# A change to a kernel

A Trainium2 kernel in raw Bass. Each change is traced through the code before it is run; then its result is given, and at the end why.

## The inputs

From the reference program:

~~~python
kernel_name = 'mk_seq_preln_d1_jaxref_r8_f9bb3d'
_drawn_inputs = setup_inputs
def setup_inputs(seed: int=0):
    np.random.seed(seed)
    _w = jnp.asarray
    def _L0_attn_setup():
        import jax, jax.numpy as jnp
        import numpy as np
        B, T, D, W = (2, 1024, 256, 128)
        PAD = -1.0
        key = jax.random.key(seed)
        k1, k2, k3 = jax.random.split(key, 3)
        x = jax.random.normal(k1, (B, T, D), jnp.float32)
        w_attn = jax.random.normal(k2, (3 * D, D), jnp.float32) * 0.02
        w_o = jax.random.normal(k3, (D, D), jnp.float32) * 0.02
        return {'x': x, 'w_attn': w_attn, 'w_o': w_o}
    _L0_attn_in = _L0_attn_setup()
    def _L0_ffn_setup():
        import jax, jax.numpy as jnp
        import numpy as np
        EPS = 1e-08
        def _quantize(w):
            gamma = jnp.mean(jnp.abs(w))
            return jnp.clip(jnp.round(w / (gamma + EPS)), -1.0, 1.0)
        def _bitlinear(x, w):
            return jnp.matmul(x, _quantize(w).T)
        key = jax.random.key(seed)
        k1, k2, k3, k4 = jax.random.split(key, 4)
        d, h = (256, 704)
        x = jax.random.normal(k1, (4, 256, d), dtype=jnp.float32)
        w1 = jax.random.normal(k2, (h, d), dtype=jnp.float32)
        w2 = jax.random.normal(k3, (h, d), dtype=jnp.float32)
        w3 = jax.random.normal(k4, (d, h), dtype=jnp.float32)
        return {'x': x, 'w1': w1, 'w2': w2, 'w3': w3}
    _L0_ffn_in = _L0_ffn_setup()
    _d = {'L0_attn_x': _L0_attn_in['x'], 'L0_attn_w_attn': _L0_attn_in['w_attn'], 'L0_attn_w_o': _L0_attn_in['w_o'], 'L0_ffn_w1': _L0_ffn_in['w1'], 'L0_ffn_w2': _L0_ffn_in['w2'], 'L0_ffn_w3': _L0_ffn_in['w3']}
    _x0 = _d['L0_attn_x']
    _d['L0_attn_x'] = jax.random.normal(jax.random.fold_in(jax.random.key(seed), 1), (8, 512, 256), dtype=_x0.dtype)
    del _x0
    return _d
def setup_inputs(seed=0):
    import zlib
    import numpy as np
    out = dict(_drawn_inputs(seed))
    spreads = {}
    factors = {'L0_attn_w_attn': 8.0, 'L0_attn_w_o': 8.0}
    for name, (base, spread) in spreads.items():
        noise = np.random.default_rng([zlib.crc32(name.encode()), seed]).standard_normal(out[name].shape)
        drawn = base * np.exp(spread * noise) if base else spread * noise
        out[name] = jnp.asarray(drawn.astype(out[name].dtype))
    for name, factor in factors.items():
        out[name] = (out[name] * factor).astype(out[name].dtype)
    return out
~~~

## The kernel

This version passes the check below. Parts that the changes do not touch are left out, as marked.

~~~python
from contextlib import ExitStack
import concourse.bass as bass
from concourse import mybir
P = 128
F32 = mybir.dt.float32
F32R = mybir.dt.float32r
BF16 = mybir.dt.bfloat16
ALU = mybir.AluOpType
ACT = mybir.ActivationFunctionType
AX_X = mybir.AxisListType.X
LN_EPS = 1e-5
QUANT_EPS = 1e-8
BIG = 3.4028234663852886e38
ZT, UV, SC, YA, XT, X2T = range(6)
A_USES = 12
FIRST_TURNS = {(0, XT): 0, (0, ZT): 2, (0, UV): 4, (1, XT): 6, (0, SC): 8, (1, ZT): 10, (0, YA): 12, (1, UV): 14,
               (0, X2T): 16}
FIRST_HIGHS = {(0, XT): 0, (0, ZT): 2, (0, UV): 4, (1, XT): 6, (1, ZT): 8, (1, UV): 10, (0, X2T): 12}
def turn_of(b, stage, last):
    if isinstance(b, int) and (b, stage) in FIRST_TURNS:
        return FIRST_TURNS[b, stage]
    if stage == XT:
        return b * A_USES - 2
    if stage == X2T:
        return b * A_USES + (10 if isinstance(b, int) and b == last else 12)
    return b * A_USES + 2 + 2 * stage
def highs_of(b, stage, last):
    if isinstance(b, int) and (b, stage) in FIRST_HIGHS:
# ... lines 29 to 34 left out
def build(nc, x, w_attn, w_o, w1, w2, w3, out):
    B, T, D = x.shape
    H = w1.shape[0]
    NB = T // P
    KD = D // P
    HC = H // P
    TAIL = H - HC * P
    assert NB == 4 and KD == 2 and TAIL == 64 and T == 512
    XB = NB * D
    NCH = 2 * HC + 1
    NU = HC + 1
    PS = 2
    WINDOW = float(P)
    x_dram = x.rearrange("b (j p) d -> p b j d", p=P)
    out_dram = out.rearrange("b (j p) d -> p b j d", p=P)
    with ExitStack() as ctx:
        def sb(name, shape, dt=F32):
            return ctx.enter_context(nc.sbuf_tensor(name, shape, dt))
        def bank(name):
            return ctx.enter_context(nc.psum_tensor(name, [P, 512], F32))
        def sem(name):
            return ctx.enter_context(nc.semaphore(name))
# ... lines 57 to 60 left out
        w12_n = sb("w12_n", [P, NCH, D])
# ... lines 62 to 64 left out
        above12, below12 = sb("above12", [P, NCH, D], BF16), sb("below12", [P, NCH, D], BF16)
# ... lines 66 to 71 left out
        thr, nthr = sb("thr", [P, 4]), sb("nthr", [P, 4])
        ident = sb("ident", [P, P])
        ident_bf, nident_bf = sb("ident_bf", [P, P], BF16), sb("nident_bf", [P, P], BF16)
        ones = sb("ones", [P, P])
        neg_half = sb("neg_half", [P, NB])
        cap01 = sb("cap01", [P, 2, 2, P])
        cap23 = sb("cap23", [P, 3, P])
        stats1, stats2 = sb("stats1", [P, NB, 6]), sb("stats2", [P, NB, 6])
        mv1, mv2 = sb("mv1", [P, NB, 2]), sb("mv2", [P, NB, 2])
        veps1, veps2 = sb("veps1", [P, NB]), sb("veps2", [P, NB])
        rstd1, rstd2 = sb("rstd1", [P, NB]), sb("rstd2", [P, NB])
        xn1, xn2 = sb("xn1", [P, NB, D]), sb("xn2", [P, NB, D])
# ... lines 84 to 92 left out
        hid_hi, hid_lo = sb("hid_hi", [P, HC, T], F32R), sb("hid_lo", [P, HC, T], F32R)
        tail_hi = sb("tail_hi", [TAIL, T], F32R)
        tail_st = sb("tail_st", [P, T], F32R)
        a_bank = [bank("a_bank0"), bank("a_bank1")]
        up_bank = [[bank(f"up{r}_{g}") for g in range(2)] for r in range(2)]
        d_bank = [bank("d_bank0"), bank("d_bank1")]
        prep_bank = [up_bank[0][0], up_bank[0][1], up_bank[1][0], up_bank[1][1]]
        x_loaded = sem("x_loaded")
        wat_loaded, wo_loaded, wv_loaded = sem("wat_loaded"), sem("wo_loaded"), sem("wv_loaded")
        w1_loaded, w2_loaded, w3_loaded = sem("w1_loaded"), sem("w2_loaded"), sem("w3_loaded")
        zeroed, consts_ready, caps_ready = sem("zeroed"), sem("consts_ready"), sem("caps_ready")
        comp_full = sem("comp_full")
        comp_hi, comp_done = sem("comp_hi"), sem("comp_done")
        wo_turned = sem("wo_turned")
        part_zeroed, part_ready = sem("part_zeroed"), sem("part_ready")
        total_ready, thr_ready = sem("total_ready"), sem("thr_ready")
        ternary_ready, below3_ready = sem("ternary_ready"), sem("below3_ready")
        tails_ready = sem("tails_ready")
        prep_full, prep_drained = sem("prep_full"), sem("prep_drained")
        stats1_done, mv1_ready, veps1_ready, rstd1_ready, xn1_ready = (
            sem("stats1_done"), sem("mv1_ready"), sem("veps1_ready"), sem("rstd1_ready"), sem("xn1_ready"))
        stats2_done, mv2_ready, veps2_ready, rstd2_ready, xn2_ready = (
            sem("stats2_done"), sem("mv2_ready"), sem("veps2_ready"), sem("rstd2_ready"), sem("xn2_ready"))
# ... lines 116 to 122 left out
        d_full, out_ready = sem("d_full"), sem("out_ready")
        stored = sem("stored")
        waits_alone = sem("waits_alone")
        block = ctx.enter_context(nc.Block())
        def wait_alone(eng, what, count):
            eng.wait_ge(what, count)
            eng.sem_inc(waits_alone, 1)
        nb12 = KD * NCH
        FILLS12 = [(0, 4), (NCH + 1, NCH + HC)] + [(4, 8), (8, 12)] + [(NCH + HC, NCH + HC + 4), (NCH + HC + 4, nb12)]
        N_FILLS = len(FILLS12) + KD * (HC + 1) // 4
        def fill_range(n):
            lo = 4 * (n - len(FILLS12))
            return FILLS12[n] if n < len(FILLS12) else (lo, lo + 4)
        def prep_bank_of(n):
            return prep_bank[n % 4] if n < len(FILLS12) else d_bank[(n - len(FILLS12)) % 2]
        def ternary_blocks(n):
            lo, hi = fill_range(n)
            if n < len(FILLS12):
                return [(above12[:, c, k * P:(k + 1) * P], below12[:, c, k * P:(k + 1) * P])
                        for k, c in (divmod(i, NCH) for i in range(lo, hi))]
            return [(above3[:, k, c * P:(c + 1) * P], below3[:, k, c * P:(c + 1) * P])
                    for c, k in (divmod(i, KD) for i in range(lo, hi))]
        def bank_of(b, stage, h):
            if isinstance(b, int) and (b, stage) == (1, XT):
                return prep_bank[2 + h]
            if isinstance(b, int) and (b, stage) == (0, X2T):
                return d_bank[h]
            return a_bank[h]
        def xT_of(b):
            return (x2T_hi, x2T_lo) if isinstance(b, int) and b == 0 else (xT_hi, xT_lo)
        def low_of(n):
            if n < HC:
                return hid_lo[:, n, :], hid[:, n % 2, :], hid_hi[:, n, :]
            return tail_st[0:TAIL, :], hid[0:TAIL, n % 2, :], tail_hi[0:TAIL, :]
        def xblk(b, j, n=1):
            return xs[:, bass.ds(b * XB + j * D, n * D)]
        @block.sync
        def _(sp):
            sp.dma_start(xblk(0, 0, NB).rearrange("p (j d) -> p j d", j=NB), x_dram[:, 0]).then_inc(x_loaded, 16)
            sp.wait_ge(x_loaded, 16)
            sp.dma_start(w12_n[:, 0:HC, :], w1[0:HC * P, :].rearrange("(c p) d -> p c d", p=P)).then_inc(w1_loaded, 16)
            sp.dma_start(w12_n[TAIL:P, 2 * HC, :], w1[HC * P:H, :]).then_inc(w1_loaded, 16)
            sp.dma_start(xblk(1, 0, NB).rearrange("p (j d) -> p j d", j=NB), x_dram[:, 1]).then_inc(x_loaded, 16)
            sp.dma_start(w12_n[:, HC:2 * HC, :], w2[0:HC * P, :].rearrange("(c p) d -> p c d", p=P)).then_inc(w2_loaded, 16)
            sp.dma_start(w12_n[0:TAIL, 2 * HC, :], w2[HC * P:H, :]).then_inc(w2_loaded, 16)
            sp.dma_start(w3_n[:, :, :], w3.rearrange("(c p) h -> p c h", p=P)).then_inc(w3_loaded, 16)
            with sp.Fori(2, B) as i:
                sp.wait_ge(x_loaded, 16 * i)
                dst = xs[:, bass.ds(i * XB, XB)].rearrange("p (j d) -> p j d", j=NB)
                src = x_dram[:, bass.ds(i, 1)].rearrange("p o j d -> p (o j) d")
                sp.dma_start(dst, src).then_inc(x_loaded, 16)
            with sp.Fori(0, B) as i:
                sp.wait_ge(out_ready, 2 * i + 2)
                dst = out_dram[:, bass.ds(i, 1)].rearrange("p o j d -> p (o j) d")
                src = xs[:, bass.ds(i * XB, XB)].rearrange("p (j d) -> p j d", j=NB)
                sp.dma_start(dst, src).then_inc(stored, 16)
            sp.wait_ge(stored, 16 * B)
        @block.tensor
        def _(pe):
            def a_take(b, stage, h, need=None):
                if isinstance(b, int) and (b, stage) in ((1, XT), (0, X2T)):
                    return bank_of(b, stage, h)
                if isinstance(b, int) and (b, stage) == (0, SC):
                    drained = turn_of(b, UV, B - 1) + h + 1
                    pe.wait_ge(a_drained, drained)
                    return a_bank[h]
                drained = turn_of(b, stage, B - 1) + h - 1
                if need is not None:
                    b0 = b if isinstance(b, int) else 3
                    if turn_of(b0, need, B - 1) + 2 > turn_of(b0, stage, B - 1) + h - 1:
                        drained = turn_of(b, need, B - 1) + 2
                if not (isinstance(drained, int) and drained <= 0):
                    pe.wait_ge(a_drained, drained)
                return a_bank[h]
            def turn(b, stage, xn, xn_ready):
                for k in range(KD):
                    bk = a_take(b, stage, k)
                    for j in range(NB):
                        if k == 0:
                            pe.wait_ge(xn_ready, b * NB + j + 1)
                        last = pe.transpose(bk[:, j * P:(j + 1) * P], xn[:, j, k * P:(k + 1) * P], ident[:, :])
                    last.then_inc(a_full, 1)
            def three(out_ap, terms):
                n = len(terms) * 3
                at = 0
                for lh, ll, rh, rl in terms:
                    for l, r in ((lh, rh), (lh, rl), (ll, rh)):
                        last = pe.matmul(out_ap, l, r, start=(at == 0), stop=(at == n - 1))
                        at += 1
                return last
            def z_products(b):
                x_hi, x_lo = xT_of(b)
                for m in range(KD):
                    bk = a_take(b, ZT, m, need=XT)
                    ms = slice(m * P, (m + 1) * P)
                    three(bk[:, :], [(m_hi[:, k, ms], m_lo[:, k, ms], x_hi[:, k, :], x_lo[:, k, :])
                                     for k in range(KD)]).then_inc(a_full, 1)
            def u_products(b):
                x_hi, x_lo = xT_of(b)
                for h in range(2):
                    bk = a_take(b, UV, h)
                    for j in (2 * h, 2 * h + 1):
                        js = slice(j * P, (j + 1) * P)
                        last = three(bk[:, (j % 2) * D:(j % 2 + 1) * D],
                                     [(x_hi[:, k, js], x_lo[:, k, js], wvo_hi[:, k, :], wvo_lo[:, k, :])
                                      for k in range(KD)])
                    last.then_inc(a_full, 1)
# ... lines 230 to 239 left out
            AT = {(0, 0): (0, 0), (0, 1): (0, P), (1, 1): (0, 2 * P), (1, 2): (0, 3 * P),
# ... lines 241 to 247 left out
                        for j in ([i - 1] if i else []) + [i]:
                            g, c = AT[(j, i)]
                            terms.append((at_hi[:, g, c:c + P], at_lo[:, g, c:c + P], u_hi[:, j, :], u_lo[:, j, :]))
                        last = three(bk[:, (i % 2) * D:(i % 2 + 1) * D], terms)
                    last.then_inc(a_full, 1)
            def up(b, n):
                if n == 0:
                    pe.wait_ge(a_drained, turn_of(b, X2T, B - 1) + 2)
                if not (isinstance(b, int) and b == 0 and n < 2):
                    pe.wait_ge(hid_ready, b * NU + n - 1)
                chunks = [n, HC + n] if n < HC else [2 * HC]
                for g, c in enumerate(chunks):
                    at = 0
# ... lines 261 to 265 left out
                last.then_inc(up_full, 1)
            def down(b, n, tokens=range(NB)):
                if isinstance(b, int) and b == B - 1 and n >= NU - 2:
                    pe.wait_ge(hid_lo_last, n - (NU - 2) + 1)
                else:
                    pe.wait_ge(hid_lo_ready, b * NU + n + 1)
                if n == HC:
                    pe.wait_ge(hid_hi_ready, b * (NU + 1) + NU + 1)
                for j in tokens:
                    if n == 0 and j % 2 == 0 and not (isinstance(b, int) and b == 0):
                        pe.wait_ge(out_ready, b * 2 + j // 2 - 1)
                    js = slice(j * P, (j + 1) * P)
                    parts = [hid_hi[:, n, js], hid_lo[:, n, js]] if n < HC else [tail_st[:, js]]
                    for q, part in enumerate(parts):
                        last = pe.matmul(d_bank[j // 2][:, (j % 2) * D:(j % 2 + 1) * D], part, w3T[:, n, :],
                                         start=(n == 0 and j % 2 == 0 and q == 0), stop=(n == NU - 1 and q == len(parts) - 1),
                                         skip_group_check=True)
                    if n == NU - 1 and j % 2 == 1:
                        last.then_inc(d_full, 1)
            def turn_ternary(ns):
                for n in ns:
                    if n >= 4:
                        pe.wait_ge(prep_drained, n - 3 if n < len(FILLS12) + 2 else n - 1)
                    for q, (hi, lo) in enumerate(ternary_blocks(n)):
                        o = prep_bank_of(n)[:, q * P:(q + 1) * P]
                        pe.matmul(o, hi, ident_bf[:, :], start=True, stop=False)
                        last = pe.matmul(o, lo, nident_bf[:, :], start=False, stop=True)
                    last.then_inc(prep_full, 1)
            def compose(bk, lhs, rhs):
                for k in range(KD):
                    for c in range(KD):
                        last = pe.matmul(bk[:, k * D:(k + 1) * D], lhs(c)[:, k * P:(k + 1) * P], rhs(c),
                                         start=(c == 0), stop=(c == KD - 1))
                last.then_inc(comp_full, 1)
            def abs_sum(w):
                c0, c1 = w * PS, (w + 1) * PS
                pe.wait_ge(part_ready, c1)
                pe.matmul(d_bank[1][:, c0:c1], ones[:, :], abs_part[:, c0:c1], start=True, stop=True).then_inc(comp_full, 1)
            pe.wait_ge(zeroed, 3)
            for _ in range(20):
                pe.matmul(prep_bank[0][:, 0:P], ones[:, :], ones[:, :], start=True, stop=True)
            pe.wait_ge(wat_loaded, 16)
            compose(d_bank[0], lambda c: wat[:, c, :], lambda c: wat[:, KD + c, :])
            pe.wait_ge(consts_ready, 1)
            pe.wait_ge(wo_loaded, 16)
            for e in range(KD):
                for c in range(KD):
# ... lines 313 to 322 left out
            pe.wait_ge(comp_done, 2)
            u_products(0)
            turn(1, XT, xn1, xn1_ready)
            abs_sum(1)
            scores(0)
            z_products(1)
            attend(0)
            abs_sum(2)
            u_products(1)
            pe.wait_ge(consts_ready, 3)
            pe.wait_ge(ternary_ready, 2)
            turn_ternary((0, 1))
            pe.wait_ge(ternary_ready, 4)
            turn_ternary((2,))
            pe.wait_ge(total_ready, 3)
            turn(0, X2T, xn2, xn2_ready)
            pe.wait_ge(tails_ready, 2)
            turn_ternary(range(3, len(FILLS12)))
            pe.wait_ge(prep_drained, len(FILLS12))
            def step(a, f, ahead, begun=False):
                if not begun:
                    z_products(a)
                up(f, 0)
                if not begun:
                    u_products(a)
                if begun:
                    pe.wait_ge(ternary_ready, 6)
                    pe.wait_ge(below3_ready, 2)
                    turn_ternary((len(FILLS12), len(FILLS12) + 1))
                up(f, 1)
                if begun:
                    turn_ternary((len(FILLS12) + 2,))
                up(f, 2)
                scores(a)
                up(f, 3)
                up(f, 4)
                attend(a)
                if begun:
                    pe.wait_ge(prep_drained, N_FILLS)
                down(f, 0)
                up(f, 5)
                if ahead:
                    turn(a + 1, XT, xn1, xn1_ready)
                down(f, 1)
                down(f, 2)
                down(f, 3)
                turn(a, X2T, xn2, xn2_ready)
                down(f, 4)
                down(f, 5)
            step(1, 0, True, begun=True)
            with pe.Fori(2, B - 1) as i:
                step(i, i - 1, True)
            step(B - 1, B - 2, False)
            last = B - 1
# ... lines 377 to 387 left out
        def _(act):
            def high_pair(b, stage, dst, halves=range(2)):
                for h in halves:
                    act.wait_ge(a_full, turn_of(b, stage, B - 1) + h + 1)
                    act.activation(dst(h), bank_of(b, stage, h)[:, :], ACT.Copy).then_inc(a_hi, 1)
            def x_high(b):
                high_pair(b, XT, lambda k: xT_of(b)[0][:, k, :])
            def z_high(b):
                high_pair(b, ZT, lambda m: z_hi[:, m, :])
            def u_high(b, halves=range(2)):
                high_pair(b, UV, lambda h: u_hi[:, 2 * h:2 * h + 2, :].rearrange("p j d -> p (j d)"), halves)
            def x2_high(b):
                high_pair(b, X2T, lambda k: x2T_hi[:, k, :])
            def squares(b, h):
                cols = slice(0, 512) if h == 0 else slice(P, 512)
                act.wait_ge(a_drained, turn_of(b, SC, B - 1) + h + 1)
                if not (isinstance(b, int) and b == 0):
                    act.wait_ge(at_lo_ready, b * 2 + h - 1)
                act.activation(sc_sq[:, h, cols], sc_pos[:, h, cols], ACT.Square, scale=1.0 / WINDOW).then_inc(sq_ready, 1)
                act.activation(at_hi[:, h, cols], sc_pos[:, h, cols], ACT.Square, scale=1.0 / WINDOW).then_inc(at_hi_ready, 1)
# ... lines 408 to 416 left out
            def hid_high(b, n):
                act.wait_ge(hid_ready, b * NU + n + 1)
                if n < HC:
                    act.activation(hid_hi[:, n, :], hid[:, n % 2, :], ACT.Copy).then_inc(hid_hi_ready, 1)
                else:
                    act.activation(tail_hi[0:TAIL, :], hid[0:TAIL, n % 2, :], ACT.Copy).then_inc(hid_hi_ready, 1)
            def tail_stack(b):
                act.activation(tail_st[TAIL:P, :], hid[0:TAIL, HC % 2, :], ACT.Copy).then_inc(hid_hi_ready, 1)
            def drain_ternary(ns):
                for n in ns:
                    act.wait_ge(prep_full, n + 1)
                    lo, hi = fill_range(n)
                    dst = w12T[:, :, :, :].rearrange("p k c q -> p (k c q)") if n < len(FILLS12) else \
                        w3T[:, :, :].rearrange("p c d -> p (c d)")
                    act.activation(dst[:, lo * P:hi * P], prep_bank_of(n)[:, 0:(hi - lo) * P], ACT.Copy)\
                       .then_inc(prep_drained, 1)
            def abs_sums(col, c, n, rows):
                act.activation(above12[rows, c:c + n, :].rearrange("p c d -> p (c d)"),
                               w12_n[rows, c:c + n, :].rearrange("p c d -> p (c d)"), ACT.Abs,
                               accum_out=abs_part[rows, col:col + 1]).then_inc(part_ready, 1)
            act.dma_start(wat[:, 0:2 * KD, :], w_attn[0:2 * D, :].rearrange("(c p) d -> p c d", p=P)).then_inc(wat_loaded, 16)
# ... lines 438 to 440 left out
            act.wait_ge(comp_full, 1)
            act.activation(m_hi[:, :, :].rearrange("p k d -> p (k d)"), d_bank[0][:, :], ACT.Copy).then_inc(comp_hi, 1)
            act.wait_ge(comp_full, 2)
            act.activation(woT[:, :, :].rearrange("p k d -> p (k d)"), d_bank[1][:, :], ACT.Copy).then_inc(wo_turned, 1)
            x_high(0)
            act.wait_ge(part_zeroed, 1)
            act.wait_ge(w1_loaded, 32)
            abs_sums(0, 0, HC, slice(0, P))
            act.wait_ge(comp_full, 3)
            act.activation(wvo_hi[:, :, :].rearrange("p k d -> p (k d)"), d_bank[0][:, :], ACT.Copy).then_inc(comp_hi, 1)
            abs_sums(1, 2 * HC, 1, slice(TAIL, P))
            z_high(0)
# ... lines 453 to 455 left out
            abs_sums(PS + 1, 2 * HC, 1, slice(0, TAIL))
            u_high(0, (1,))
            x_high(1)
            squares(0, 0)
            squares(0, 1)
            z_high(1)
            act.wait_ge(w3_loaded, 16)
            for k in range(KD):
                act.activation(above3[:, k, 0:H], w3_n[:, k, :], ACT.Abs, accum_out=abs_part[:, 2 * PS + k:2 * PS + k + 1])\
                   .then_inc(part_ready, 1)
            u_high(1)
            drain_ternary((0, 1))
            x2_high(0)
            drain_ternary(range(2, len(FILLS12)))
            def step(a, f, ahead, begun=False):
                if not begun:
                    z_high(a)
                gates(f, 0)
                if not begun:
                    u_high(a, (0,))
                hid_high(f, 0)
                if not begun:
                    u_high(a, (1,))
                if begun:
                    drain_ternary((len(FILLS12), len(FILLS12) + 1))
                for n in (1, 2):
                    gates(f, n)
                    hid_high(f, n)
                    if begun and n == 1:
                        drain_ternary((len(FILLS12) + 2,))
                squares(a, 0)
                squares(a, 1)
                for n in (3, 4):
                    gates(f, n)
                    hid_high(f, n)
                gates(f, 5)
                if ahead:
                    x_high(a + 1)
                hid_high(f, 5)
                tail_stack(f)
                x2_high(a)
# ... lines 497 to 510 left out
        def _(dve):
            def block_stats(b, stats, stats_done, blocks=range(NB)):
                for j in blocks:
                    dve.bn_stats(stats[:, j, :], xblk(b, j)).then_inc(stats_done, 1)
            def moments(b, stats, stats_done, mv, mv_ready, blocks=range(NB)):
                wait_alone(dve, stats_done, b * NB + blocks[-1] + 1)
                for j in blocks:
                    dve.bn_aggr(mv[:, j, :], stats[:, j, :]).then_inc(mv_ready, 1)
            def normalise(b, mv, rstd, rstd_ready, xn, xn_ready, blocks=range(NB), pieces=1):
                dve.wait_ge(rstd_ready, b * pieces + blocks[0] * pieces // NB + 1)
                for j in blocks:
                    dve.tensor_scalar(xn[:, j, :], xblk(b, j), mv[:, j, 0:1], rstd[:, j:j + 1],
                                      ALU.subtract, ALU.mult).then_inc(xn_ready, 1)
            def low(b, stage, h, hi, dst):
                dve.wait_ge(a_hi, highs_of(b, stage, B - 1) + h + 1)
                dve.tensor_tensor(dst, bank_of(b, stage, h)[:, :], hi.bitcast(F32), ALU.subtract).then_inc(a_drained, 1)
            def x_low(b):
                for k in range(KD):
                    low(b, XT, k, xT_of(b)[0][:, k, :], xT_of(b)[1][:, k, :])
            def z_low(b, chunks=range(KD)):
                for m in chunks:
                    low(b, ZT, m, z_hi[:, m, :], z_lo[:, m, :])
            def u_low(b, halves=range(2)):
                for h in halves:
                    hs = slice(2 * h, 2 * h + 2)
                    low(b, UV, h, u_hi[:, hs, :].rearrange("p j d -> p (j d)"),
                        u_lo[:, hs, :].rearrange("p j d -> p (j d)"))
            def x2_low(b):
                for k in range(KD):
                    low(b, X2T, k, x2T_hi[:, k, :], x2T_lo[:, k, :])
            def mask(b, h):
                dve.wait_ge(a_full, turn_of(b, SC, B - 1) + h + 1)
                if not (isinstance(b, int) and b == 0):
                    dve.wait_ge(at_hi_ready, b * 2 + h - 1)
                cap = cap01[:, :, :, :].rearrange("p a c q -> p (a c q)") if h == 0 else \
                    cap23[:, :, :].rearrange("p a q -> p (a q)")
                cols = slice(0, 512) if h == 0 else slice(P, 512)
                dve.scalar_tensor_tensor(out=sc_pos[:, h, cols], in0=a_bank[h][:, cols], scalar=0.0, in1=cap,
                                         op0=ALU.max, op1=ALU.min).then_inc(a_drained, 1)
            def add_attention(b):
                for h in range(2):
                    dve.wait_ge(a_full, turn_of(b, YA, B - 1) + h + 1)
                    dve.tensor_tensor(xblk(b, 2 * h, 2), a_bank[h][:, :], xblk(b, 2 * h, 2), ALU.add).then_inc(a_drained, 1)
                    if h == 1:
                        moments(b, stats2, stats2_done, mv2, mv2_ready, (0, 1))
                    wait_alone(dve, a_drained, turn_of(b, YA, B - 1) + h + 1)
                    block_stats(b, stats2, stats2_done, (2 * h, 2 * h + 1))
                moments(b, stats2, stats2_done, mv2, mv2_ready, (2, 3))
            def hidden(b, n):
                dve.wait_ge(gate_ready, b * NU + n + 1)
                if not (isinstance(b, int) and b == 0 and n < 2):
                    dve.wait_ge(hid_lo_ready, b * NU + n - 1)
                if n == HC % 2 and not (isinstance(b, int) and b == 0):
                    dve.wait_ge(hid_hi_ready, b * (NU + 1))
                rows = slice(0, P) if n < HC else slice(0, TAIL)
                dve.tensor_tensor(hid[rows, n % 2, :], up_bank[n % 2][1 if n < HC else 0][rows, :], gate[rows, n % 2, :],
                                  ALU.mult).then_inc(hid_ready, 1)
            def add_ffn(b):
                for h in range(2):
                    dve.wait_ge(d_full, b * 2 + h + 1)
                    dve.tensor_tensor(xblk(b, 2 * h, 2), d_bank[h][:, :], xblk(b, 2 * h, 2), ALU.add).then_inc(out_ready, 1)
            dve.memset(abs_part[:, :], 0.0).then_inc(part_zeroed, 1)
            dve.wait_ge(x_loaded, 16)
            block_stats(0, stats1, stats1_done)
            moments(0, stats1, stats1_done, mv1, mv1_ready)
            normalise(0, mv1, rstd1, rstd1_ready, xn1, xn1_ready)
            dve.wait_ge(comp_hi, 1)
            dve.tensor_tensor(m_lo[:, :, :].rearrange("p k d -> p (k d)"), d_bank[0][:, :],
                              m_hi[:, :, :].rearrange("p k d -> p (k d)").bitcast(F32), ALU.subtract).then_inc(comp_done, 1)
            x_low(0)
            dve.wait_ge(x_loaded, 32)
            block_stats(1, stats1, stats1_done)
            moments(1, stats1, stats1_done, mv1, mv1_ready)
            dve.wait_ge(comp_hi, 2)
            dve.tensor_tensor(wvo_lo[:, :, :].rearrange("p k d -> p (k d)"), d_bank[0][:, :],
                              wvo_hi[:, :, :].rearrange("p k d -> p (k d)").bitcast(F32), ALU.subtract).then_inc(comp_done, 1)
            def thresholds(w, tail_rows=None):
                dve.wait_ge(comp_full, 4 + w)
                dve.tensor_reduce(abs_total[:, w:w + 1], d_bank[1][:, w * PS:(w + 1) * PS], AX_X, ALU.add)\
                   .then_inc(total_ready, 1)
                dve.wait_ge(total_ready, w + 1)
                half_mean, half_eps = 0.5 / (H * D), 0.5 * QUANT_EPS
                for t, sign in ((thr, 1.0), (nthr, -1.0)):
                    for rows, c in [(slice(0, P), w)] + ([(tail_rows, 3)] if tail_rows else []):
                        dve.tensor_scalar(t[rows, c:c + 1], abs_total[rows, w:w + 1], sign * half_mean, sign * half_eps,
                                          ALU.mult, ALU.add).then_inc(thr_ready, 1)
            def compare(out, src, t, c, op):
                dve.tensor_scalar(out, src, t[:, c:c + 1], None, op).then_inc(ternary_ready, 1)
            z_low(0, (0,))
            thresholds(0, slice(TAIL, P))
            z_low(0, (1,))
            normalise(1, mv1, rstd1, rstd1_ready, xn1, xn1_ready)
            u_low(0, (0,))
            dve.wait_ge(thr_ready, 4)
            compare(above12[:, 0:HC, :], w12_n[:, 0:HC, :], thr, 0, ALU.is_gt)
            u_low(0, (1,))
            x_low(1)
            thresholds(1, slice(0, TAIL))
            compare(below12[:, 0:HC, :], w12_n[:, 0:HC, :], nthr, 0, ALU.is_lt)
            dve.wait_ge(caps_ready, 4)
            mask(0, 0)
            dve.wait_ge(thr_ready, 8)
            compare(above12[:, HC:2 * HC, :], w12_n[:, HC:2 * HC, :], thr, 1, ALU.is_gt)
            mask(0, 1)
            z_low(1, (0,))
            compare(below12[:, HC:2 * HC, :], w12_n[:, HC:2 * HC, :], nthr, 1, ALU.is_lt)
            z_low(1, (1,))
            add_attention(0)
            thresholds(2)
            normalise(0, mv2, rstd2, rstd2_ready, xn2, xn2_ready, (0, 1), 2)
            normalise(0, mv2, rstd2, rstd2_ready, xn2, xn2_ready, (2, 3), 2)
            u_low(1)
            x2_low(0)
            dve.wait_ge(thr_ready, 10)
            compare(above3[:, :, 0:H], w3_n[:, :, :], thr, 2, ALU.is_gt)
            compare(above3[:, :, H:H3], w3_n[:, :, HC * P:H], thr, 2, ALU.is_gt)
            def step(a, f, ahead, begun=False):
                if not begun:
                    z_low(a)
                hidden(f, 0)
                if ahead:
                    wait_alone(dve, x_loaded, 16 * a + 32)
                    block_stats(a + 1, stats1, stats1_done)
                    moments(a + 1, stats1, stats1_done, mv1, mv1_ready)
                if not begun:
                    u_low(a)
                hidden(f, 1)
                if ahead:
                    normalise(a + 1, mv1, rstd1, rstd1_ready, xn1, xn1_ready)
                hidden(f, 2)
                mask(a, 0)
                mask(a, 1)
                hidden(f, 3)
                hidden(f, 4)
                add_attention(a)
                normalise(a, mv2, rstd2, rstd2_ready, xn2, xn2_ready, (0, 1), 2)
                hidden(f, 5)
                normalise(a, mv2, rstd2, rstd2_ready, xn2, xn2_ready, (2, 3), 2)
                if ahead:
                    x_low(a + 1)
                x2_low(a)
                add_ffn(f)
            step(1, 0, True, begun=True)
            with dve.Fori(2, B - 1) as i:
# ... lines 655 to 660 left out
                dve.wait_ge(hid_hi_ready, last * (NU + 1) + n + 1)
                o, i, h = low_of(n)
                dve.tensor_tensor(o, i, h.bitcast(F32), ALU.subtract).then_inc(hid_lo_last, 1)
            add_ffn(last)
        @block.gpsimd
        def _(pool):
            def inv_std(n, mv, mv_ready, veps, veps_ready, rstd, rstd_ready, pieces, piece):
                js = slice(piece * NB // pieces, (piece + 1) * NB // pieces)
                wait_alone(pool, mv_ready, n * (NB // pieces) + NB // pieces)
                pool.tensor_scalar(veps[:, js], mv[:, js, 1], LN_EPS, None, ALU.add).then_inc(veps_ready, 1)
                pool.wait_ge(veps_ready, n + 1)
                pool.tensor_tensor(rstd[:, js], veps[:, js], neg_half[:, js], ALU.pow).then_inc(rstd_ready, 1)
            def inv_std1(b):
                inv_std(b, mv1, mv1_ready, veps1, veps1_ready, rstd1, rstd1_ready, 1, 0)
            def inv_std2(b):
                for piece in range(2):
                    inv_std(b * 2 + piece, mv2, mv2_ready, veps2, veps2_ready, rstd2, rstd2_ready, 2, piece)
            def hid_low(b, n):
                pool.wait_ge(hid_hi_ready, b * (NU + 1) + n + 1)
                o, i, h = low_of(n)
                pool.tensor_tensor(o, i, h.bitcast(F32), ALU.subtract).then_inc(hid_lo_ready, 1)
            def at_low(b):
                for h in range(2):
# ... lines 684 to 688 left out
            pool.memset(ident[:, :], 0.0).then_inc(zeroed, 1)
            pool.memset(neg_half[:, :], -0.5).then_inc(zeroed, 1)
            pool.memset(ones[:, :], 1.0).then_inc(zeroed, 1)
            pool.wait_ge(zeroed, 3)
            pool.affine_select(out=ident[:, :], in_=ident[:, :], compare_op=ALU.not_equal, fill=1.0, base=0,
                               pattern=[[-1, P]], channel_multiplier=1).then_inc(consts_ready, 1)
            inv_std1(0)
            pool.memset(cap01[:, :, :, :], BIG).then_inc(zeroed, 1)
            pool.memset(cap23[:, :, :], BIG).then_inc(zeroed, 1)
            pool.wait_ge(zeroed, 5)
            same = dict(compare_op=ALU.is_ge, fill=0.0, base=0, channel_multiplier=-1)
            before = dict(compare_op=ALU.is_ge, fill=0.0, base=0, channel_multiplier=1)
            pool.affine_select(out=cap01[:, :, 0, :], in_=cap01[:, :, 0, :], pattern=[[0, 2], [1, P]], **same).then_inc(caps_ready, 1)
            pool.affine_select(out=cap01[:, :, 1, :], in_=cap01[:, :, 1, :], pattern=[[0, 2], [-1, P]], **before).then_inc(caps_ready, 1)
            pool.affine_select(out=cap23[:, 0:2, :], in_=cap23[:, 0:2, :], pattern=[[0, 2], [1, P]], **same).then_inc(caps_ready, 1)
            pool.affine_select(out=cap23[:, 2, :], in_=cap23[:, 2, :], pattern=[[-1, P]], **before).then_inc(caps_ready, 1)
            pool.wait_ge(consts_ready, 1)
            pool.tensor_copy(ident_bf[:, :], ident[:, :]).then_inc(consts_ready, 1)
            pool.tensor_scalar(nident_bf[:, :], ident[:, :], -1.0, None, ALU.mult).then_inc(consts_ready, 1)
            inv_std1(1)
            at_low(0)
            pool.wait_ge(thr_ready, 8)
            for t, out, op in ((thr, above12, ALU.is_gt), (nthr, below12, ALU.is_lt)):
                pool.tensor_scalar(out[:, 2 * HC, :], w12_n[:, 2 * HC, :], t[:, 3:4], None, op).then_inc(tails_ready, 1)
            inv_std2(0)
            pool.wait_ge(w3_loaded, 16)
# ... lines 715 to 718 left out
            def step(a, f, ahead):
                hid_low(f, 0)
                if ahead:
                    inv_std1(a + 1)
                hid_low(f, 1)
                hid_low(f, 2)
                at_low(a)
                hid_low(f, 3)
                hid_low(f, 4)
                inv_std2(a)
                hid_low(f, 5)
# ... lines 730 to 735 left out
_INS = ['L0_attn_x', 'L0_attn_w_attn', 'L0_attn_w_o', 'L0_ffn_w1', 'L0_ffn_w2', 'L0_ffn_w3']
def kernel(**inputs):
# ... lines 738 to 743 left out
    for name in _INS:
        a = _np.ascontiguousarray(inputs[name])
        arrays[f"in_{name}_dram"] = a
        args.append(nc.dram_tensor(f"in_{name}_dram", a.shape, _mybir.dt.from_np(a.dtype), kind="ExternalInput").ap())
    shape = inputs['L0_attn_x'].shape
    args.append(nc.dram_tensor("out_0_dram", shape, _mybir.dt.float32, kind="ExternalOutput").ap())
# ... lines 750 to 753 left out
~~~

## The check

Each version is built for the chip and then run in the instruction-level simulator with its race detector on. The run must end, and the outputs must be finite and agree with the reference within bounds. A version can fail by a data race, a semaphore race, a deadlock, NaN or inf, wrong values, a read of memory that it has not written, or a refusal by the build. The simulator fills memory that was never written with NaN and refuses most reads of bytes that still belong to an earlier tile.

## Change 1, to the kernel above

~~~diff
--- before.py
+++ after.py
@@ -97,7 +97,7 @@
         up_bank = [[bank(f"up{r}_{g}") for g in range(2)] for r in range(2)]
         d_bank = [bank("d_bank0"), bank("d_bank1")]
         prep_bank = [up_bank[0][0], up_bank[0][1], up_bank[1][0], up_bank[1][1]]
-        x_loaded = sem("x_loaded")
+        x0_half_loaded, x_loaded = sem("x0_half_loaded"), sem("x_loaded")
         wat_loaded, wo_loaded, wv_loaded = sem("wat_loaded"), sem("wo_loaded"), sem("wv_loaded")
         w1_loaded, w2_loaded, w3_loaded = sem("w1_loaded"), sem("w2_loaded"), sem("w3_loaded")
         zeroed, consts_ready, caps_ready = sem("zeroed"), sem("consts_ready"), sem("caps_ready")
@@ -158,7 +158,9 @@
             return xs[:, bass.ds(b * XB + j * D, n * D)]
         @block.sync
         def _(sp):
-            sp.dma_start(xblk(0, 0, NB).rearrange("p (j d) -> p j d", j=NB), x_dram[:, 0]).then_inc(x_loaded, 16)
+            for h, loaded in enumerate((x0_half_loaded, x_loaded)):
+                sp.dma_start(xblk(0, 2 * h, 2).rearrange("p (j d) -> p j d", j=2), x_dram[:, 0, 2 * h:2 * h + 2])\
+                  .then_inc(loaded, 16)
             sp.wait_ge(x_loaded, 16)
             sp.dma_start(w12_n[:, 0:HC, :], w1[0:HC * P, :].rearrange("(c p) d -> p c d", p=P)).then_inc(w1_loaded, 16)
             sp.dma_start(w12_n[TAIL:P, 2 * HC, :], w1[HC * P:H, :]).then_inc(w1_loaded, 16)
@@ -171,12 +173,16 @@
                 dst = xs[:, bass.ds(i * XB, XB)].rearrange("p (j d) -> p j d", j=NB)
                 src = x_dram[:, bass.ds(i, 1)].rearrange("p o j d -> p (o j) d")
                 sp.dma_start(dst, src).then_inc(x_loaded, 16)
-            with sp.Fori(0, B) as i:
+            with sp.Fori(0, B - 1) as i:
                 sp.wait_ge(out_ready, 2 * i + 2)
                 dst = out_dram[:, bass.ds(i, 1)].rearrange("p o j d -> p (o j) d")
                 src = xs[:, bass.ds(i * XB, XB)].rearrange("p (j d) -> p j d", j=NB)
                 sp.dma_start(dst, src).then_inc(stored, 16)
-            sp.wait_ge(stored, 16 * B)
+            for h in range(2):
+                sp.wait_ge(out_ready, 2 * B - 1 + h)
+                sp.dma_start(out_dram[:, B - 1, 2 * h:2 * h + 2], xblk(B - 1, 2 * h, 2).rearrange("p (j d) -> p j d", j=2))\
+                  .then_inc(stored, 16)
+            sp.wait_ge(stored, 16 * (B + 1))
         @block.tensor
         def _(pe):
             def a_take(b, stage, h, need=None):
@@ -251,6 +257,8 @@
                         last = three(bk[:, (i % 2) * D:(i % 2 + 1) * D], terms)
                     last.then_inc(a_full, 1)
             def up(b, n):
+                if isinstance(b, int) and b == 0 and n in (0, HC - 1):
+                    pe.wait_ge(prep_drained, len(FILLS12) - (n == 0))
                 if n == 0:
                     pe.wait_ge(a_drained, turn_of(b, X2T, B - 1) + 2)
                 if not (isinstance(b, int) and b == 0 and n < 2):
@@ -302,7 +310,7 @@
                 pe.wait_ge(part_ready, c1)
                 pe.matmul(d_bank[1][:, c0:c1], ones[:, :], abs_part[:, c0:c1], start=True, stop=True).then_inc(comp_full, 1)
             pe.wait_ge(zeroed, 3)
-            for _ in range(20):
+            for _ in range(12):
                 pe.matmul(prep_bank[0][:, 0:P], ones[:, :], ones[:, :], start=True, stop=True)
             pe.wait_ge(wat_loaded, 16)
             compose(d_bank[0], lambda c: wat[:, c, :], lambda c: wat[:, KD + c, :])
@@ -326,19 +334,18 @@
             abs_sum(1)
             scores(0)
             z_products(1)
+            pe.wait_ge(consts_ready, 3)
+            pe.wait_ge(ternary_ready, 2)
+            turn_ternary((0, 1))
             attend(0)
             abs_sum(2)
             u_products(1)
-            pe.wait_ge(consts_ready, 3)
-            pe.wait_ge(ternary_ready, 2)
-            turn_ternary((0, 1))
             pe.wait_ge(ternary_ready, 4)
             turn_ternary((2,))
             pe.wait_ge(total_ready, 3)
             turn(0, X2T, xn2, xn2_ready)
             pe.wait_ge(tails_ready, 2)
             turn_ternary(range(3, len(FILLS12)))
-            pe.wait_ge(prep_drained, len(FILLS12))
             def step(a, f, ahead, begun=False):
                 if not begun:
                     z_products(a)
@@ -366,8 +373,9 @@
                 down(f, 1)
                 down(f, 2)
                 down(f, 3)
+                down(f, 4, (0, 1))
                 turn(a, X2T, xn2, xn2_ready)
-                down(f, 4)
+                down(f, 4, (2, 3))
                 down(f, 5)
             step(1, 0, True, begun=True)
             with pe.Fori(2, B - 1) as i:
@@ -459,14 +467,15 @@
             squares(0, 0)
             squares(0, 1)
             z_high(1)
+            drain_ternary((0, 1))
             act.wait_ge(w3_loaded, 16)
             for k in range(KD):
                 act.activation(above3[:, k, 0:H], w3_n[:, k, :], ACT.Abs, accum_out=abs_part[:, 2 * PS + k:2 * PS + k + 1])\
                    .then_inc(part_ready, 1)
             u_high(1)
-            drain_ternary((0, 1))
+            drain_ternary((2,))
             x2_high(0)
-            drain_ternary(range(2, len(FILLS12)))
+            drain_ternary(range(3, len(FILLS12)))
             def step(a, f, ahead, begun=False):
                 if not begun:
                     z_high(a)
@@ -516,8 +525,8 @@
                 wait_alone(dve, stats_done, b * NB + blocks[-1] + 1)
                 for j in blocks:
                     dve.bn_aggr(mv[:, j, :], stats[:, j, :]).then_inc(mv_ready, 1)
-            def normalise(b, mv, rstd, rstd_ready, xn, xn_ready, blocks=range(NB), pieces=1):
-                dve.wait_ge(rstd_ready, b * pieces + blocks[0] * pieces // NB + 1)
+            def normalise(b, mv, rstd, rstd_ready, piece, xn, xn_ready, blocks=range(NB)):
+                dve.wait_ge(rstd_ready, piece)
                 for j in blocks:
                     dve.tensor_scalar(xn[:, j, :], xblk(b, j), mv[:, j, 0:1], rstd[:, j:j + 1],
                                       ALU.subtract, ALU.mult).then_inc(xn_ready, 1)
@@ -570,10 +579,12 @@
                     dve.wait_ge(d_full, b * 2 + h + 1)
                     dve.tensor_tensor(xblk(b, 2 * h, 2), d_bank[h][:, :], xblk(b, 2 * h, 2), ALU.add).then_inc(out_ready, 1)
             dve.memset(abs_part[:, :], 0.0).then_inc(part_zeroed, 1)
-            dve.wait_ge(x_loaded, 16)
-            block_stats(0, stats1, stats1_done)
-            moments(0, stats1, stats1_done, mv1, mv1_ready)
-            normalise(0, mv1, rstd1, rstd1_ready, xn1, xn1_ready)
+            for h, loaded in enumerate((x0_half_loaded, x_loaded)):
+                dve.wait_ge(loaded, 16)
+                block_stats(0, stats1, stats1_done, (2 * h, 2 * h + 1))
+                moments(0, stats1, stats1_done, mv1, mv1_ready, (2 * h, 2 * h + 1))
+            for h in range(2):
+                normalise(0, mv1, rstd1, rstd1_ready, h + 1, xn1, xn1_ready, (2 * h, 2 * h + 1))
             dve.wait_ge(comp_hi, 1)
             dve.tensor_tensor(m_lo[:, :, :].rearrange("p k d -> p (k d)"), d_bank[0][:, :],
                               m_hi[:, :, :].rearrange("p k d -> p (k d)").bitcast(F32), ALU.subtract).then_inc(comp_done, 1)
@@ -599,26 +610,26 @@
             z_low(0, (0,))
             thresholds(0, slice(TAIL, P))
             z_low(0, (1,))
-            normalise(1, mv1, rstd1, rstd1_ready, xn1, xn1_ready)
+            normalise(1, mv1, rstd1, rstd1_ready, 3, xn1, xn1_ready)
             u_low(0, (0,))
             dve.wait_ge(thr_ready, 4)
             compare(above12[:, 0:HC, :], w12_n[:, 0:HC, :], thr, 0, ALU.is_gt)
             u_low(0, (1,))
             x_low(1)
-            thresholds(1, slice(0, TAIL))
-            compare(below12[:, 0:HC, :], w12_n[:, 0:HC, :], nthr, 0, ALU.is_lt)
             dve.wait_ge(caps_ready, 4)
             mask(0, 0)
+            thresholds(1, slice(0, TAIL))
+            mask(0, 1)
+            compare(below12[:, 0:HC, :], w12_n[:, 0:HC, :], nthr, 0, ALU.is_lt)
+            z_low(1, (0,))
             dve.wait_ge(thr_ready, 8)
             compare(above12[:, HC:2 * HC, :], w12_n[:, HC:2 * HC, :], thr, 1, ALU.is_gt)
-            mask(0, 1)
-            z_low(1, (0,))
-            compare(below12[:, HC:2 * HC, :], w12_n[:, HC:2 * HC, :], nthr, 1, ALU.is_lt)
             z_low(1, (1,))
             add_attention(0)
+            compare(below12[:, HC:2 * HC, :], w12_n[:, HC:2 * HC, :], nthr, 1, ALU.is_lt)
             thresholds(2)
-            normalise(0, mv2, rstd2, rstd2_ready, xn2, xn2_ready, (0, 1), 2)
-            normalise(0, mv2, rstd2, rstd2_ready, xn2, xn2_ready, (2, 3), 2)
+            normalise(0, mv2, rstd2, rstd2_ready, 1, xn2, xn2_ready, (0, 1))
+            normalise(0, mv2, rstd2, rstd2_ready, 2, xn2, xn2_ready, (2, 3))
             u_low(1)
             x2_low(0)
             dve.wait_ge(thr_ready, 10)
@@ -636,16 +647,16 @@
                     u_low(a)
                 hidden(f, 1)
                 if ahead:
-                    normalise(a + 1, mv1, rstd1, rstd1_ready, xn1, xn1_ready)
+                    normalise(a + 1, mv1, rstd1, rstd1_ready, a + 3, xn1, xn1_ready)
                 hidden(f, 2)
                 mask(a, 0)
                 mask(a, 1)
                 hidden(f, 3)
                 hidden(f, 4)
                 add_attention(a)
-                normalise(a, mv2, rstd2, rstd2_ready, xn2, xn2_ready, (0, 1), 2)
+                normalise(a, mv2, rstd2, rstd2_ready, a * 2 + 1, xn2, xn2_ready, (0, 1))
                 hidden(f, 5)
-                normalise(a, mv2, rstd2, rstd2_ready, xn2, xn2_ready, (2, 3), 2)
+                normalise(a, mv2, rstd2, rstd2_ready, a * 2 + 2, xn2, xn2_ready, (2, 3))
                 if ahead:
                     x_low(a + 1)
                 x2_low(a)
@@ -664,17 +675,17 @@
             add_ffn(last)
         @block.gpsimd
         def _(pool):
-            def inv_std(n, mv, mv_ready, veps, veps_ready, rstd, rstd_ready, pieces, piece):
-                js = slice(piece * NB // pieces, (piece + 1) * NB // pieces)
-                wait_alone(pool, mv_ready, n * (NB // pieces) + NB // pieces)
-                pool.tensor_scalar(veps[:, js], mv[:, js, 1], LN_EPS, None, ALU.add).then_inc(veps_ready, 1)
-                pool.wait_ge(veps_ready, n + 1)
-                pool.tensor_tensor(rstd[:, js], veps[:, js], neg_half[:, js], ALU.pow).then_inc(rstd_ready, 1)
+            def inv_std(piece, mv, mv_ready, count, veps, veps_ready, rstd, rstd_ready, blocks=slice(0, NB)):
+                wait_alone(pool, mv_ready, count)
+                pool.tensor_scalar(veps[:, blocks], mv[:, blocks, 1], LN_EPS, None, ALU.add).then_inc(veps_ready, 1)
+                pool.wait_ge(veps_ready, piece + 1)
+                pool.tensor_tensor(rstd[:, blocks], veps[:, blocks], neg_half[:, blocks], ALU.pow).then_inc(rstd_ready, 1)
             def inv_std1(b):
-                inv_std(b, mv1, mv1_ready, veps1, veps1_ready, rstd1, rstd1_ready, 1, 0)
+                inv_std(b + 1, mv1, mv1_ready, (b + 1) * NB, veps1, veps1_ready, rstd1, rstd1_ready)
             def inv_std2(b):
-                for piece in range(2):
-                    inv_std(b * 2 + piece, mv2, mv2_ready, veps2, veps2_ready, rstd2, rstd2_ready, 2, piece)
+                for h in range(2):
+                    inv_std(b * 2 + h, mv2, mv2_ready, b * NB + 2 * h + 2, veps2, veps2_ready, rstd2, rstd2_ready,
+                            slice(2 * h, 2 * h + 2))
             def hid_low(b, n):
                 pool.wait_ge(hid_hi_ready, b * (NU + 1) + n + 1)
                 o, i, h = low_of(n)
@@ -692,7 +703,8 @@
             pool.wait_ge(zeroed, 3)
             pool.affine_select(out=ident[:, :], in_=ident[:, :], compare_op=ALU.not_equal, fill=1.0, base=0,
                                pattern=[[-1, P]], channel_multiplier=1).then_inc(consts_ready, 1)
-            inv_std1(0)
+            for h in range(2):
+                inv_std(h, mv1, mv1_ready, 2 * h + 2, veps1, veps1_ready, rstd1, rstd1_ready, slice(2 * h, 2 * h + 2))
             pool.memset(cap01[:, :, :, :], BIG).then_inc(zeroed, 1)
             pool.memset(cap23[:, :, :], BIG).then_inc(zeroed, 1)
             pool.wait_ge(zeroed, 5)
~~~

### Trace

1. The hunks, in order.
- `x0_half_loaded`: new semaphore.
- `block.sync`: sequence 0 of `xs` loads in two halves. The last store splits into two, and `stored` ends at 16*(B+1).
- `up`: new waits on `prep_drained` for b = 0 at n = 0 and n = HC-1.
- Warm-up: 20 matmuls become 12, in `prep_bank[0]`.
- PE: `turn_ternary((0, 1))` moves ahead of `attend(0)`, and `pe.wait_ge(prep_drained, len(FILLS12))` goes.
- PE `step`: `down(f, 4)` is split around `turn(a, X2T, ...)`.
- ACT: drains 0 and 1 move ahead of the w3 sums, and drain 2 ahead of `x2_high(0)`.
- DVE: `normalise` takes a piece count, sequence 0 statistics go by halves, and the masks, thresholds and compares are reordered.
- Pool: `inv_std` takes piece, count and blocks, and sequence 0 runs as two pieces.

2. Loads. Half 0 raises `x0_half_loaded` to 16 and half 1 raises `x_loaded` to 16. Does anyone read half 0 on the wrong semaphore? DVE runs `dve.wait_ge(loaded, 16)` for each half before its `block_stats`, and the later DVE readers follow both waits. The sequence 1 load is issued after SP's `wait_ge(x_loaded, 16)`, so one semaphore never has two loads in flight. The Trainium skill's DMA page asks for the full 16 from each load, and each load has it. Closed.

3. Stores. B = 8: the loop makes 7 stores, then the waits `out_ready` 15 and 16 precede one store each. `add_ffn(last)` raises 15 after blocks 0-1 and 16 after blocks 2-3. The first half store reads blocks 0-1 while DVE writes 2-3, which are disjoint bytes. The total is 9*16 = 144 = 16*(B+1). Both sides of the DMA are [128, 2, 256]. Closed.

4. Statistics counts. Sequence 0: `stats1_done` waits 2 and 4; `mv1_ready` waits 2 and 4; `veps1_ready` 1 and 2; `rstd1_ready` 1 and 2, matching `h + 1`. Sequence 1: `inv_std(b + 1, ...)` has piece 2, count 8, `veps` wait 3 and `rstd` 3, matching the literal 3. A middle trip, a = 4: sequence 5 makes `rstd1_ready` 7 = a+3. For the second norm, `a * 2 + 1` with a = 4 waits 9, and pieces 8 and 9 produce 9 and 10. Does `moments(1)` overwrite `mv1` under Pool's read? It comes after `normalise(0)`, which waited for `rstd1_ready` 2. Closed.

5. Does the DVE reorder make a cycle? `mask(0, 0)` waits a_full 9. PE reaches `scores(0)` after `abs_sum(1)`, which needs `part_ready` 4 from ACT sums that wait only for loads and earlier stages. Neither needs `thresholds(1)`. `z_products(1)` needs a_drained 9 and 10, the two masks. PE then waits `ternary_ready` 2, and the second compare, on `below12[:, 0:HC, :]`, directly follows `mask(0, 1)`. ACT's early drains need `prep_full` 1 and 2, from those fills; `consts_ready` 3 is raised by Pool before `at_low(0)`. The w3 sums follow, and `abs_sum(2)` runs on them.

6. `ternary_ready` 4 now arrives after `add_attention(0)`. PE asks for 4 only after `attend(0)` and `u_products(1)`, whose waits 13 and 14 are raised within `add_attention(0)`. No cycle appears.

7. `d_bank[1]`: can `abs_sum(2)` meet the reduce of `thresholds(1)`? The YA take in `attend(0)` should need a_drained 11, from `z_low(1, (0,))`, which follows that reduce. The attend lines are partly left out; `a_take` gives 12+0-1 = 11 for its first bank. `turn(0, X2T)` writes `d_bank` after `total_ready` 3. Closed on the take rule.

8. Split `down(f, 4, ...)`: start is set only at n == 0 and j even, stop only at n == 5, and both calls wait the same `hid_lo_ready` count. `turn(a, X2T)` for a >= 1 uses `a_bank`. No group is restarted.

9. Fills and banks. HC = 5, NCH = 11, `nb12` = 22. Fills 0 to 5 are (0,4), (12,16), (4,8), (8,12), (16,20), (20,22). `prep_bank_of(n)` is `prep_bank[n % 4]`: fills 0 and 4 in `up_bank[0][0]`, 1 and 5 in `up_bank[0][1]`, 2 in `up_bank[1][0]`, 3 in `up_bank[1][1]`. Refills: n = 4 waits `prep_drained` 1 and n = 5 waits 2, so each old fill is out first. `x_low(1)` frees banks 2 and 3 before fills 2 and 3. The refills hold.

10. Do the new waits in `up` cover the weights? `up(0, 0)` takes chunks 0 and 5: blocks 0, 5, 11, 16, in fills 0, 2, 3, 4. Five drains suffice. `up(0, 4)` takes chunks 4 and 9: blocks 4, 9, 15, 20; block 20 is in fill 5, and n = 4 waits for six. `up(0, 3)` has block 19, fill 4. The weights are covered.

11. Do the same waits cover the output banks? The removed `pe.wait_ge(prep_drained, len(FILLS12))` had waited for all six drains. Now `up(0, 0)` waits `len(FILLS12) - (n == 0)` = 5, so fill 4 is out of `up_bank[0][0]`. But `up(0, 0)` has two chunks, g = 0 and g = 1. Its matmul lines are left out, yet `hidden` reads the second product at `up_bank[n % 2][1 if n < HC else 0]`, so g = 1 lands in `up_bank[0][1]`. That is the bank of fill 5, 256 columns that ACT still has to copy after `prep_full` 6.

12. Does any other wait order that copy before the write? `up(0, 0)` also waits a_drained `turn_of(0, X2T) + 2` = 18, from `x2_low(0)`. That follows `x2_high(0)`, which precedes `drain_ternary(range(3, len(FILLS12)))` on ACT, so it says nothing of drain 5. The hid_ready wait is skipped for b = 0 and n < 2. In `step(1, 0, True, begun=True)`, `z_products` is skipped, so `up` comes directly after fill 5. `prep_drained` 5 is raised by drain 4, while drain 5 is the next ACT instruction. PE's write of `up_bank[0][1]` and ACT's read of it are unordered. The Trainium skill's PSUM page says a TensorE write and a ScalarE read of one bank and quadrant need a semaphore between them. The g = 0 matmuls in front only shift time.

13. The remaining banks: `up(0, 1)` writes `up_bank[1]`, whose fills 2 and 3 are drained at count 4. `up(0, 2)` rewrites `up_bank[0]` after `hid_ready` 1, whose gate follows drain 5 on ACT. Only the first trip is exposed.

14. Weighing: loads, stores, counts and the new engine orders close. The g = 1 output of `up(0, 0)` against the drain of fill 5 in `up_bank[0][1]` has no ordering on any schedule, though timing might keep the two apart. The forecast is a data race on that PSUM bank.

Verdict before the run: it fails with a data race (chance of passing: 9 in 100).

### Result

The version failed with a data race.

~~~text
PsumBankConflict: PSUM bank conflict (core 0): PE WRITE(up0_1) and the earlier Activation READ(up0_1) both use PSUM bank 3, partitions 0-31, and nothing orders them: the earlier instruction is Activation instruction #36 and engine PE is only synchronized with Activation instructions through #35.
Prior Instruction I-1281 : ACT Activation wait:S[prep_full]>=6 out=[dt.float32r@w12T_set+2560:[[2816, 128], [1, 256]]] in=[dt.float32@up0_1_set:[[512, 128], [1, 256]], 0, 1, 0] func=ActivationFunctionType.Copy  update:S[prep_drained]++1
Current Instruction I-374 :  PE Matmult out=[dt.float32@up0_1_set:[[512, 128], [1, 512]]] in=[dt.float32r@x2T_hi_set:[[1024, 128], [1, 512]], dt.float32r@w12T_set+640:[[2816, 128], [1, 128]]] start_tensor_calc=True stop_tensor_calc=False tile_size=(128, 128) tile_position=(0, 0) 
~~~

## Trying a fix

Steps 11 and 12 found it. PE's I-374 reads w12T_set+640, chunk 5, so it is the g = 1 matmul; ACT's I-1281 is fill 5's drain, raising prep_drained to 6. The g = 1 write needs count 6; g = 0 may keep 5.

~~~diff
--- before.py
+++ after.py
@@ -266,4 +266,6 @@
                 chunks = [n, HC + n] if n < HC else [2 * HC]
                 for g, c in enumerate(chunks):
+                    if isinstance(b, int) and b == 0 and n == 0 and g == 1:
+                        pe.wait_ge(prep_drained, len(FILLS12))
                     at = 0
                     for k in range(KD):
~~~

PE now sees prep_drained 6 before it writes up_bank[0][1], and 5 still covers g = 0 in up_bank[0][0]. Fill 5 is issued earlier on PE, and ACT's drains wait for nothing behind g = 1, so no cycle arises. Counts do not change. The left-out matmul lines likely sit inside the g loop. The remaining risk is another race that the early stop hid, though the other reordered stages recount cleanly. Chance of passing: 88 in 100.

The patched version passed the check.

The pass bears out the cause. It would not by itself show that the left-out matmuls sit inside the g loop; the patch's context line `for k in range(KD):`, indented under that loop, supports it. No reordered hunk was tested alone, and the patched version was not run on a chip. The patch cures the fault and gives up only g = 1's overlap with fill 5's drain. The `HC - 1` wait is now redundant. "ACT's drains wait for nothing behind g = 1" holds through fill 5; drain 6 needs `prep_full` 7, from a fill issued after `up(0, 0)`.

## Why change 1 failed

The deciding rule, in the Trainium skill's PSUM page and in the message: two engines on one bank and quadrant need an order between them. Before the change, `pe.wait_ge(prep_drained, len(FILLS12))` gave it ahead of all of `step`. A chip could be harmed as well: an overlap raises the collision error and gives wrong reads, and an early write replaces blocks 20 and 21 before they are copied.

The trace in hindsight. Steps 11 and 12 decided it, and the message settles the guess in step 11 about left-out matmul lines.

Step 2 is too wide in "one semaphore never has two loads in flight": true of `x_loaded`, but `w1_loaded` and `w2_loaded` each carry two loads, and ACT waits for 32 on the first.

Step 7 rested on left-out attend lines, and step 13 partly on the left-out gates. The first message does not reach them. The patched version keeps those DVE and early ACT orders and passed as a whole.

To carry over. When one full drain wait is split into smaller counts at each consumer, check each count twice: for the weights that the consumer reads, and for every PSUM bank that it writes, each chunk's bank included.
